# Merging the last two half pieces of the batch into one full piece, and moving the last tile's PSUM accumulators

A Trainium2 kernel in raw Bass, reviewed for correctness before it was run.

## The reference

~~~python
import numpy as np
import jax
import jax.numpy as jnp
def _softmax(x, axis=-1):
    return jax.nn.softmax(x, axis=axis)
def _gelu(x):
    return jax.nn.gelu(x, approximate=True)
def _silu(x):
    return jax.nn.silu(x)
def _sigmoid(x):
    return jax.nn.sigmoid(x)
def _layernorm(x, axis=-1, eps=1e-05):
    m = jnp.mean(x, axis=axis, keepdims=True)
    v = jnp.var(x, axis=axis, keepdims=True)
    return (x - m) / jnp.sqrt(v + eps)
def _scatter_add(tgt, idx, src, axis=0):
    return tgt.at[idx].add(src)
def _segment_sum(src, seg, n):
    return jax.ops.segment_sum(src, seg, n)
kernel_name = 'mk_dlrm_tower_d1_rec_r8_90fccf'
def setup_inputs(seed: int=0):
    np.random.seed(seed)
    _w = jnp.asarray
    def _rec_inputs():
        import jax
        import jax.numpy as jnp
        _tk = jax.random.key(seed)
        ids = jnp.stack([jax.random.randint(jax.random.fold_in(_tk, 200 + f), (512,), 0, v, jnp.int32) for f, v in enumerate([1250, 1000, 1250, 1250, 12500, 1250, 125000, 1000, 12500, 1250, 1250, 1250, 12500, 1000, 12500, 12500, 1000, 12500, 1250, 1000, 1250, 1000, 12500, 1000, 1250, 1000])], axis=1)
        tbl_0 = 0.05 * jax.random.normal(jax.random.fold_in(_tk, 500 + 0), (1250, 128), jnp.float32)
        tbl_1 = 0.05 * jax.random.normal(jax.random.fold_in(_tk, 500 + 1), (1000, 128), jnp.float32)
        tbl_2 = 0.05 * jax.random.normal(jax.random.fold_in(_tk, 500 + 2), (1250, 128), jnp.float32)
        tbl_3 = 0.05 * jax.random.normal(jax.random.fold_in(_tk, 500 + 3), (1250, 128), jnp.float32)
        tbl_4 = 0.05 * jax.random.normal(jax.random.fold_in(_tk, 500 + 4), (12500, 128), jnp.float32)
        tbl_5 = 0.05 * jax.random.normal(jax.random.fold_in(_tk, 500 + 5), (1250, 128), jnp.float32)
        tbl_6 = 0.05 * jax.random.normal(jax.random.fold_in(_tk, 500 + 6), (125000, 128), jnp.float32)
        tbl_7 = 0.05 * jax.random.normal(jax.random.fold_in(_tk, 500 + 7), (1000, 128), jnp.float32)
        tbl_8 = 0.05 * jax.random.normal(jax.random.fold_in(_tk, 500 + 8), (12500, 128), jnp.float32)
        tbl_9 = 0.05 * jax.random.normal(jax.random.fold_in(_tk, 500 + 9), (1250, 128), jnp.float32)
        tbl_10 = 0.05 * jax.random.normal(jax.random.fold_in(_tk, 500 + 10), (1250, 128), jnp.float32)
        tbl_11 = 0.05 * jax.random.normal(jax.random.fold_in(_tk, 500 + 11), (1250, 128), jnp.float32)
        tbl_12 = 0.05 * jax.random.normal(jax.random.fold_in(_tk, 500 + 12), (12500, 128), jnp.float32)
        tbl_13 = 0.05 * jax.random.normal(jax.random.fold_in(_tk, 500 + 13), (1000, 128), jnp.float32)
        tbl_14 = 0.05 * jax.random.normal(jax.random.fold_in(_tk, 500 + 14), (12500, 128), jnp.float32)
        tbl_15 = 0.05 * jax.random.normal(jax.random.fold_in(_tk, 500 + 15), (12500, 128), jnp.float32)
        tbl_16 = 0.05 * jax.random.normal(jax.random.fold_in(_tk, 500 + 16), (1000, 128), jnp.float32)
        tbl_17 = 0.05 * jax.random.normal(jax.random.fold_in(_tk, 500 + 17), (12500, 128), jnp.float32)
        tbl_18 = 0.05 * jax.random.normal(jax.random.fold_in(_tk, 500 + 18), (1250, 128), jnp.float32)
        tbl_19 = 0.05 * jax.random.normal(jax.random.fold_in(_tk, 500 + 19), (1000, 128), jnp.float32)
        tbl_20 = 0.05 * jax.random.normal(jax.random.fold_in(_tk, 500 + 20), (1250, 128), jnp.float32)
        tbl_21 = 0.05 * jax.random.normal(jax.random.fold_in(_tk, 500 + 21), (1000, 128), jnp.float32)
        tbl_22 = 0.05 * jax.random.normal(jax.random.fold_in(_tk, 500 + 22), (12500, 128), jnp.float32)
        tbl_23 = 0.05 * jax.random.normal(jax.random.fold_in(_tk, 500 + 23), (1000, 128), jnp.float32)
        tbl_24 = 0.05 * jax.random.normal(jax.random.fold_in(_tk, 500 + 24), (1250, 128), jnp.float32)
        tbl_25 = 0.05 * jax.random.normal(jax.random.fold_in(_tk, 500 + 25), (1000, 128), jnp.float32)
        _rk = jax.random.fold_in(_tk, 7)
        r_dense_features = -0.000520686 + 1.00062 * jax.random.normal(jax.random.fold_in(_rk, 101), (512, 128), jnp.float32)
        W_top1 = 0.0405887 * jax.random.normal(jax.random.fold_in(_tk, 801), (607, 512), jnp.float32)
        W_top2 = 0.0441942 * jax.random.normal(jax.random.fold_in(_tk, 802), (512, 256), jnp.float32)
        W_top3 = 0.0625 * jax.random.normal(jax.random.fold_in(_tk, 803), (256, 1), jnp.float32)
        b_top1 = jnp.zeros((512,), jnp.float32)
        b_top2 = jnp.zeros((256,), jnp.float32)
        return (r_dense_features, ids, tbl_0, tbl_1, tbl_2, tbl_3, tbl_4, tbl_5, tbl_6, tbl_7, tbl_8, tbl_9, tbl_10, tbl_11, tbl_12, tbl_13, tbl_14, tbl_15, tbl_16, tbl_17, tbl_18, tbl_19, tbl_20, tbl_21, tbl_22, tbl_23, tbl_24, tbl_25, W_top1, b_top1, W_top2, b_top2, W_top3)
    r_dense_features, ids, tbl_0, tbl_1, tbl_2, tbl_3, tbl_4, tbl_5, tbl_6, tbl_7, tbl_8, tbl_9, tbl_10, tbl_11, tbl_12, tbl_13, tbl_14, tbl_15, tbl_16, tbl_17, tbl_18, tbl_19, tbl_20, tbl_21, tbl_22, tbl_23, tbl_24, tbl_25, W_top1, b_top1, W_top2, b_top2, W_top3 = _rec_inputs()
    def _L0_rec_setup():
        import jax, jax.numpy as jnp
        import numpy as np
        NUM_SPARSE = 26
        EMBED_DIM = 128
        BATCH = 2048
        key = jax.random.key(seed)
        k1, k2 = jax.random.split(key)
        dense_features = jax.random.normal(k1, (BATCH, EMBED_DIM), dtype=jnp.float32)
        sparse_features = jax.random.normal(k2, (BATCH, NUM_SPARSE, EMBED_DIM), dtype=jnp.float32)
        return {'dense_features': dense_features, 'sparse_features': sparse_features}
    _L0_rec_all = _L0_rec_setup()
    _L0_rec_in = {k: v for k, v in _L0_rec_all.items() if k in ()}
    del _L0_rec_all
    return {'r_dense_features': r_dense_features, 'ids': ids, 'tbl_0': tbl_0, 'tbl_1': tbl_1, 'tbl_2': tbl_2, 'tbl_3': tbl_3, 'tbl_4': tbl_4, 'tbl_5': tbl_5, 'tbl_6': tbl_6, 'tbl_7': tbl_7, 'tbl_8': tbl_8, 'tbl_9': tbl_9, 'tbl_10': tbl_10, 'tbl_11': tbl_11, 'tbl_12': tbl_12, 'tbl_13': tbl_13, 'tbl_14': tbl_14, 'tbl_15': tbl_15, 'tbl_16': tbl_16, 'tbl_17': tbl_17, 'tbl_18': tbl_18, 'tbl_19': tbl_19, 'tbl_20': tbl_20, 'tbl_21': tbl_21, 'tbl_22': tbl_22, 'tbl_23': tbl_23, 'tbl_24': tbl_24, 'tbl_25': tbl_25, 'W_top1': W_top1, 'b_top1': b_top1, 'W_top2': W_top2, 'b_top2': b_top2, 'W_top3': W_top3}
def reference(r_dense_features, ids, tbl_0, tbl_1, tbl_2, tbl_3, tbl_4, tbl_5, tbl_6, tbl_7, tbl_8, tbl_9, tbl_10, tbl_11, tbl_12, tbl_13, tbl_14, tbl_15, tbl_16, tbl_17, tbl_18, tbl_19, tbl_20, tbl_21, tbl_22, tbl_23, tbl_24, tbl_25, W_top1, b_top1, W_top2, b_top2, W_top3):
    import jax
    import jax.numpy as jnp
    def _L0_rec_ref(dense_features, sparse_features):
        import jax, jax.numpy as jnp
        import numpy as np
        NUM_SPARSE = 26
        EMBED_DIM = 128
        BATCH = 2048
        F = NUM_SPARSE + 1
        combined = jnp.concatenate([dense_features[:, None, :], sparse_features], axis=1)
        interactions = jnp.einsum('bfd,bgd->bfg', combined, combined)
        iu, ju = jnp.triu_indices(F, k=1)
        interactions_flat = interactions[:, iu, ju]
        return jnp.concatenate([dense_features, interactions_flat], axis=1)
    e = jnp.stack([tbl_0[ids[:, 0]], tbl_1[ids[:, 1]], tbl_2[ids[:, 2]], tbl_3[ids[:, 3]], tbl_4[ids[:, 4]], tbl_5[ids[:, 5]], tbl_6[ids[:, 6]], tbl_7[ids[:, 7]], tbl_8[ids[:, 8]], tbl_9[ids[:, 9]], tbl_10[ids[:, 10]], tbl_11[ids[:, 11]], tbl_12[ids[:, 12]], tbl_13[ids[:, 13]], tbl_14[ids[:, 14]], tbl_15[ids[:, 15]], tbl_16[ids[:, 16]], tbl_17[ids[:, 17]], tbl_18[ids[:, 18]], tbl_19[ids[:, 19]], tbl_20[ids[:, 20]], tbl_21[ids[:, 21]], tbl_22[ids[:, 22]], tbl_23[ids[:, 23]], tbl_24[ids[:, 24]], tbl_25[ids[:, 25]]], axis=1)
    z = _L0_rec_ref(r_dense_features, e)
    z = z.reshape(z.shape[0], -1)
    h = jnp.concatenate([z, r_dense_features], axis=1)
    h = jnp.maximum(h @ W_top1 + b_top1, 0.0)
    h = jnp.maximum(h @ W_top2 + b_top2, 0.0)
    y = h @ W_top3
    return y
_drawn_inputs = setup_inputs
def setup_inputs(seed=0):
    import zlib
    import numpy as np
    out = dict(_drawn_inputs(seed))
    spreads = {'b_top1': (0.0, 0.1), 'b_top2': (0.0, 0.1)}
    factors = {}
    for name, (base, spread) in spreads.items():
        noise = np.random.default_rng([zlib.crc32(name.encode()), seed]).standard_normal(out[name].shape)
        drawn = base * np.exp(spread * noise) if base else spread * noise
        out[name] = jnp.asarray(drawn.astype(out[name].dtype))
    for name, factor in factors.items():
        out[name] = (out[name] * factor).astype(out[name].dtype)
    return out
~~~

## The kernel before

This version passed the check below.

~~~python
from contextlib import ExitStack
import numpy as np
import concourse.bass as bass
from concourse import mybir
F32 = mybir.dt.float32
F32R = mybir.dt.float32r
I32 = mybir.dt.int32
I16 = mybir.dt.int16
ALU = mybir.AluOpType
ACT = mybir.ActivationFunctionType
TABLES = 26
FEATURES = TABLES + 1
SLOTS = 32
COLUMNS = 14
PAIR_PARTS = 4
HOT_GROUPS = ((0,), (2, 3), (1, 7), (13, 16), (19, 21), (23, 25))
GROUP_PARTS = (10, 10, 8, 8, 8, 8)
HOT = tuple(i for group in HOT_GROUPS for i in group)
HOT_PARTS = tuple(parts for group, parts in zip(HOT_GROUPS, GROUP_PARTS) for i in group)
GATHERED = tuple(i for i in range(TABLES) if i not in HOT)
PIECE_PARTS = 4
def group_cuts(g):
    if g == 0:
        return ((0, 2), (2, 4), (6, 4))
    return tuple((c, min(PIECE_PARTS, GROUP_PARTS[g] - c)) for c in range(0, GROUP_PARTS[g], PIECE_PARTS))
PIECES_HOT = [(g, t, c, count) for g in range(len(HOT_GROUPS)) for c, count in group_cuts(g) for t in range(len(HOT_GROUPS[g]))]
PARTS = [(g, c) for g in range(len(HOT_GROUPS)) for c in range(GROUP_PARTS[g])]
UNIT, BLOCK = 32, 64
TOGETHER = 4
UNITS_PER_TILE = 4
GROUPS = 3
SINGLE = len(GATHERED) - GROUPS * TOGETHER
PASSES = 1 + UNITS_PER_TILE
GATHERS = SINGLE + UNITS_PER_TILE * GROUPS
TURN_BEHIND = {(1, 4): 0, (1, 9): 1, (2, 3): 2, (2, 7): 3, (3, 3): 4, (3, 7): 5, (4, 3): 6, (4, 7): 7, (5, 3): 8, (5, 7): 9}
LOW_BEHIND = ((0, 1), (0, 3), (0, 5), (0, 7), (0, 9), (1, 0), (1, 2), (1, 4), (1, 5), (1, 7), (1, 9), (2, 0), (2, 2), (2, 5), (2, 7), (3, 0), (3, 2), (3, 5), (3, 7), (4, 0), (4, 2), (4, 5), (4, 7), (5, 0), (5, 2))
WARM = (4, 3)
FEATURE_OF = (0, *(1 + i for i in HOT), *(1 + i for i in GATHERED))
def pair_places():
    for k in range(4):
        for g in range(SLOTS):
            for i in range(PAIR_PARTS):
                c = 4 * i + k
                if g >= FEATURES or c >= COLUMNS:
                    yield 32 * k + g, i, None, False
                elif c + 1 <= g <= c + 13:
                    yield 32 * k + g, i, (c, g), False
                elif c + COLUMNS < FEATURES and g != c + COLUMNS:
                    yield 32 * k + g, i, (min(g, c + COLUMNS), max(g, c + COLUMNS)), True
                else:
                    yield 32 * k + g, i, None, False
FREE_ROWS = ((27, 5, 0, 4), (59, 5, 0, 4), (91, 5, 0, 3), (64, 64, 3, 1), (123, 5, 0, 3))
def dense_places():
    return [(p, i) for row, rows, part, parts in FREE_ROWS for i in range(part, part + parts) for p in range(row, row + rows)]
def pieces():
    whole = [(n * BLOCK, BLOCK) for n in range(7)]
    return whole + [(7 * BLOCK, UNIT), (7 * BLOCK + UNIT, UNIT)]
PIECES = pieces()
def sample_order():
    return [first + (2 * h + a) * (size // 4) + q for first, size in PIECES for q in range(size // 4) for a in range(2) for h in range(2)]
def pieces_through(sample):
    return sum(first + count <= sample for first, count in PIECES)
def pass_of(u):
    return PASSES * (u // UNITS_PER_TILE) + 1 + u % UNITS_PER_TILE
def dlrm_program(nc, ids, gathered_tables, hot_ids, hot_tables, dense_t, dense_f, w_pairs, w_dense, w2, columns, last_rows, late_rows, y):
    dim, batch = dense_f.shape
    P = 128
    tiles, units, blocks = batch // P, batch // UNIT, batch // BLOCK
    tile_blocks, quads = P // BLOCK, BLOCK // 4
    hidden1, hidden2 = w_pairs.shape[2], w2.shape[1]
    n1, n2 = hidden1 // P, hidden2 // P
    n_hot, n_groups, n_pieces = len(HOT), len(HOT_GROUPS), len(PIECES_HOT)
    piece_ring, ids_ring, rows_ring, hot_ring = 8, 3, 9, 8
    passes = tiles * PASSES
    widest = max(GROUPS, SINGLE)
    assert hidden1 == 512 and 1 + n_hot + len(GATHERED) == FEATURES
    with ExitStack() as ctx:
        def sbuf(name, shape, dt=F32):
            return ctx.enter_context(nc.sbuf_tensor(name, shape, dt))
        def psum(name, shape):
            return ctx.enter_context(nc.psum_tensor(name, shape, F32))
        def sem(name):
            return ctx.enter_context(nc.semaphore(name))
        ids_sb = sbuf("ids_sb", [P, tiles + 1, GATHERS], I32)
        row_at = sbuf("row_at", [P, tiles, GATHERS], I32)
        rows = sbuf("rows", [P, rows_ring, widest, dim])
        dense_sb = sbuf("dense_sb", [P, batch])
        features_t = sbuf("features_t", [P, batch // 2, SLOTS, 2])
        pairs = sbuf("pairs", [P, 2, 2, PAIR_PARTS, P])
        late_sb = sbuf("late_sb", [P, PAIR_PARTS], I32)
        w_pairs_sb = sbuf("w_pairs_sb", [P, PAIR_PARTS, hidden1])
        w_dense_sb = sbuf("w_dense_sb", [P, 2, hidden1])
        w2_sb = sbuf("w2_sb", [P, n1, hidden2])
        b1_sb = sbuf("b1_sb", [P, n1])
        last_rows_sb = sbuf("last_rows_sb", [P, 2, hidden2])
        hidden1_t = sbuf("hidden1_t", [P, n1, P])
        biased2 = sbuf("biased2", [P, hidden2])
        weighed2 = sbuf("weighed2", [P, 2, hidden2])
        ones = sbuf("ones", [1, P])
        y_columns = sbuf("y_columns", [P, tiles])
        y_rows = sbuf("y_rows", [tiles, P])
        ident = sbuf("ident", [P, P])
        row_ids = sbuf("row_ids", [P, 2, max(GROUP_PARTS)])
        hot_ids_sb = sbuf("hot_ids_sb", [P, ids_ring, 2, batch], I16)
        table_sb = sbuf("table_sb", [P, piece_ring, PIECE_PARTS * dim])
        table_hi = sbuf("table_hi", [P, piece_ring, PIECE_PARTS * dim], F32R)
        table_lo = sbuf("table_lo", [P, piece_ring, PIECE_PARTS * dim], F32R)
        one_hot = sbuf("one_hot", [P, hot_ring, 2, batch], F32R)
        turn_ps = psum("turn_ps", [P, 2, 512])
        gram_ps = psum("gram_ps", [P, 2, quads, 2 * SLOTS])
        layer1_ps = psum("layer1_ps", [P, 512])
        layer2_ps = psum("layer2_ps", [P, 512])
        first_ids_in, ids_in, dense_in, rows_found = sem("first_ids_in"), sem("ids_in"), sem("dense_in"), sem("rows_found")
        hot_ids_in = [sem(f"hot_ids_in{g}") for g in range(n_groups)]
        piece_in = [sem(f"piece_in{q}") for q in range(n_pieces)]
        weights_in, pair_weights_in, dense_weights_in = sem("weights_in"), sem("pair_weights_in"), sem("dense_weights_in")
        w_summed, w_joined = sem("w_summed"), sem("w_joined")
        slots_zeroed, pairs_zeroed = sem("slots_zeroed"), sem("pairs_zeroed")
        ones_made = sem("ones_made")
        ident_zeroed, ident_made, row_ids_made = sem("ident_zeroed"), sem("ident_made"), sem("row_ids_made")
        hi_made, hi_banked, lo_made, one_hot_made = sem("hi_made"), sem("hi_banked"), sem("lo_made"), sem("one_hot_made")
        part_used, hot_placed, last_placed = sem("part_used"), sem("hot_placed"), sem("last_placed")
        dense_joined = [sem(f"dense_joined{t}") for t in range(tiles)]
        rows_in = [sem(f"rows_in{p}") for p in range(passes)]
        last_rows_in = sem("last_rows_in")
        turned, placed = sem("turned"), sem("placed")
        dense_placed = sem("dense_placed")
        gram_done, pairs_act, pairs_dve, folded = sem("gram_done"), sem("pairs_act"), sem("pairs_dve"), sem("folded")
        layer1_done, layer1_out = sem("layer1_done"), sem("layer1_out")
        layer2_done, layer2_biased = sem("layer2_done"), sem("layer2_biased")
        y_out, y_turned, y_copied, y_stored = sem("y_out"), sem("y_turned"), sem("y_copied"), sem("y_stored")
        n_other_loads = 4
        n_w_runs = sum(d == 0 or dense_places()[d - 1] != (p - 1, i) for d, (p, i) in enumerate(dense_places()[:dim]))
        first_gathered = 1 + n_hot
        def samples_of(p):
            t, h = p // PASSES, p % PASSES - 1
            return (t * P, P) if h < 0 else (t * P + h * UNIT, UNIT)
        def gathers_of(p):
            return SINGLE if p % PASSES == 0 else GROUPS
        def tables_of(p):
            return SINGLE if p % PASSES == 0 else GROUPS * TOGETHER
        def pass_columns(p):
            first, size = samples_of(p)
            at = first_gathered if size == P else first_gathered + SINGLE
            return features_t[:, first // 2:(first + size) // 2, at:at + tables_of(p), :]
        def turned_pass(p):
            first, size = samples_of(p)
            return turn_ps[:, p % 2, 0:tables_of(p) * size].rearrange("p (s b two) -> p b s two", two=2, b=size // 2)
        last_turned = turn_ps[:, passes % 2, 0:UNIT * TOGETHER]
        def pair_block(n, j, k):
            count = len(range(k, COLUMNS, 4))
            first, size = PIECES[n]
            nq = size // 4
            b = first % P + nq * j
            at = FEATURES * (j % 2)
            src = gram_ps[32 * j:32 * j + FEATURES, n % 2, 0:nq, at:at + 2 * COLUMNS].rearrange("p q (h c) -> p h c q", h=2)
            return pairs[32 * k:32 * k + FEATURES, first // P % 2, :, 0:count, b:b + nq], src[:, :, k:k + 4 * (count - 1) + 1:4, :]
        def quadrants_of_act(n):
            return (0,) if n == 7 else (0, 1)
        def hot_bank(g, t):
            return gram_ps[:, g % 2, t * quads // 2:(t + 1) * quads // 2, :].rearrange("p q c -> p (q c)")
        hi_banks = [layer1_ps[:, :], layer2_ps[:, :]]
        def row_id(g, c):
            return row_ids[:, int(GROUP_PARTS[g] != GROUP_PARTS[-1]), c:c + 1]
        def tables_through(g):
            return sum(len(group) for group in HOT_GROUPS[:g + 1])
        def hot_table(g, t):
            return tables_through(g) - len(HOT_GROUPS[g]) + t
        def parts_through(g, c):
            return PARTS.index((g, c)) + 1
        def piece_uses(q):
            g, t, first, count = PIECES_HOT[q]
            return parts_through(g, first + count - 1)
        def pieces_of(g):
            return [q for q, piece in enumerate(PIECES_HOT) if piece[0] == g]
        def piece_columns(of, q, c=None):
            g, t, first, count = PIECES_HOT[q]
            span = slice(0, count * dim) if c is None else slice((c - first) * dim, (c - first + 1) * dim)
            return of[:, q % piece_ring, span]
        def piece_with(g, t, c):
            return [q for q, (pg, pt, first, count) in enumerate(PIECES_HOT) if (pg, pt) == (g, t) and first <= c < first + count][0]
        def one_hot_at(g, c):
            return one_hot[:, PARTS.index((g, c)) % hot_ring, :, :]
        layer1_at = [layer1_ps[:, m * P:(m + 1) * P] for m in range(n1)]
        layer2_at = [layer2_ps[:, h * hidden2:(h + 1) * hidden2] for h in range(2)]
        spare = gram_ps[:, 1, quads // 2:quads // 2 + 2, :].rearrange("p q c -> p (q c)")
        last_layer1_at = [layer1_ps[:, 0:P], turn_ps[:, 0, 0:P], turn_ps[:, 1, 0:P], spare]
        y_rows_at = layer1_ps[0:tiles, P:2 * P]
        def piece_in_memory(q):
            g, t, first, count = PIECES_HOT[q]
            at = (sum(HOT_PARTS[:hot_table(g, t)]) + first) * dim
            return hot_tables[:, at:at + count * dim]
        with nc.Block() as block:
            @block.sync
            def _(sp):
                def load_hot_ids(g):
                    first, size = hot_table(g, 0), len(HOT_GROUPS[g])
                    if g >= ids_ring:
                        sp.wait_ge(one_hot_made, parts_through(g - ids_ring, GROUP_PARTS[g - ids_ring] - 1))
                    sp.dma_start(hot_ids_sb[:, g % ids_ring, 0:size, :], hot_ids[:, first:first + size, :]).then_inc(hot_ids_in[g], 16)
                def load_piece(q):
                    if q >= piece_ring:
                        sp.wait_ge(lo_made, q - piece_ring + 1)
                    sp.dma_start(piece_columns(table_sb, q), piece_in_memory(q)).then_inc(piece_in[q], 16)
                sp.dma_start(ids_sb[:, 0:2, :], ids[:, 0:2, :]).then_inc(first_ids_in, 16)
                for q in pieces_of(0):
                    load_piece(q)
                for g in range(1, n_groups):
                    load_hot_ids(g)
                    for q in pieces_of(g):
                        load_piece(q)
                    if g == 1:
                        sp.dma_start(ids_sb[:, 2:, :], ids[:, 2:, :]).then_inc(ids_in, 16)
                    if g == 3:
                        sp.dma_start(w_dense_sb[:, :, :], w_dense).then_inc(dense_weights_in, 16)
                        sp.dma_start(dense_sb[:, :], dense_f).then_inc(dense_in, 16)
                        sp.dma_start(w_pairs_sb[:, :, :], w_pairs).then_inc(pair_weights_in, 16)
                sp.dma_start(w2_sb[:, :, :], w2.rearrange("(c p) n -> p c n", p=P)).then_inc(weights_in, 16)
                sp.dma_start(last_rows_sb[:, :, :], last_rows.broadcast_to([P, 2, hidden2])).then_inc(weights_in, 16)
                sp.dma_start(b1_sb[:, :], columns).then_inc(weights_in, 16)
                sp.dma_start(late_sb[:, :], late_rows).then_inc(weights_in, 16)
                def join_dense(t):
                    at = 0
                    for row, rows_, part, parts in FREE_ROWS:
                        sp.dma_start(pairs[row:row + rows_, t % 2, 0, part:part + parts, :],
                                     dense_t[at:at + rows_ * parts, t * P:(t + 1) * P].rearrange("(i r) b -> r i b", i=parts)
                                     ).then_inc(dense_joined[t], 16)
                        at += rows_ * parts
                sp.wait_ge(w_summed, 1)
                sp.wait_ge(pair_weights_in, 16)
                for d, (p, i) in enumerate(dense_places()[:dim]):
                    if d == 0 or dense_places()[d - 1] != (p - 1, i):
                        run = 1
                        while d + run < dim and dense_places()[d + run] == (p + run, i):
                            run += 1
                        sp.dma_start(w_pairs_sb[p:p + run, i, :], w_dense_sb[d:d + run, 0, :]).then_inc(w_joined, 16)
                sp.wait_ge(pairs_zeroed, 1)
                join_dense(0)
                join_dense(1)
                for t in range(tiles - 2):
                    sp.wait_ge(layer1_done, (t + 1) * n1)
                    join_dense(t + 2)
                sp.wait_ge(y_copied, 1)
                sp.dma_start(y.rearrange("(t p) o -> t (p o)", p=P), y_rows[:, :]).then_inc(y_stored, 16)
                sp.wait_ge(y_stored, 16)
            @block.gpsimd
            def _(pool):
                nc.gpsimd.memset(ident[:, :], 0.0).then_inc(ident_zeroed, 1)
                for kind, parts in enumerate((GROUP_PARTS[-1], max(GROUP_PARTS))):
                    nc.gpsimd.iota(row_ids[:, kind, 0:parts], pattern=[[1, parts]], base=0, channel_multiplier=parts,
                                   allow_small_or_imprecise_dtypes=True).then_inc(row_ids_made, 1)
                pool.wait_ge(ident_zeroed, 1)
                nc.gpsimd.affine_select(out=ident[:, :], in_=ident[:, :], compare_op=ALU.not_equal, fill=1.0,
                                        base=0, pattern=[[-1, P]], channel_multiplier=1).then_inc(ident_made, 1)
                nc.gpsimd.memset(features_t[:, batch // 4:, FEATURES:SLOTS, :], 0.0).then_inc(slots_zeroed, 1)
                nc.gpsimd.memset(pairs[:, :, 1, :, :], 0.0).then_inc(pairs_zeroed, 1)
                for t in range(tiles):
                    pool.wait_ge(rows_found, 1 + min(t, 1))
                    for h in range(PASSES):
                        p = PASSES * t + h
                        if p >= rows_ring:
                            pool.wait_ge(turned, p - rows_ring + 1)
                        for m in range(gathers_of(p)):
                            at = m if h == 0 else SINGLE + (h - 1) * GROUPS + m
                            pool.indirect_dma_start(rows[:, p % rows_ring, m, :], None, gathered_tables,
                                                    bass.IndirectOffsetOnAxis(ap=row_at[:, t, at:at + 1], axis=0)
                                                    ).then_inc(last_rows_in if t == tiles - 1 and at == GATHERS - 1
                                                               else rows_in[p], 16)
            @block.scalar
            def _(act):
                act.dma_start(hot_ids_sb[:, 0, 0:1, :], hot_ids[:, 0:1, :]).then_inc(hot_ids_in[0], 16)
                def place_pass(p):
                    act.wait_ge(turned, p + 1)
                    act.copy(pass_columns(p), turned_pass(p)).then_inc(placed, 1)
                def place_last_pass():
                    p, most = passes - 1, TOGETHER * (GROUPS - 1)
                    act.wait_ge(turned, p + 1)
                    act.copy(pass_columns(p)[:, :, 0:most, :], turned_pass(p)[:, :, 0:most, :]).then_inc(placed, 1)
                    act.wait_ge(turned, p + 2)
                    act.copy(pass_columns(p)[:, :, most:, :], last_turned.rearrange("p (s b two) -> p b s two", two=2, s=TOGETHER)).then_inc(placed, 1)
                def split(these):
                    for q in these:
                        act.wait_ge(piece_in[q], 16)
                        if q >= piece_ring:
                            act.wait_ge(part_used, piece_uses(q - piece_ring))
                        nc.scalar.activation(piece_columns(table_hi, q), piece_columns(table_sb, q), ACT.Copy).then_inc(hi_made, 1)
                    for q in these:
                        if q >= 2:
                            act.wait_ge(lo_made, q - 1)
                        act.wait_ge(hi_made, q + 1)
                        nc.scalar.activation(hi_banks[q % 2][:, 0:PIECES_HOT[q][3] * dim], piece_columns(table_hi, q).bitcast(F32),
                                             ACT.Copy).then_inc(hi_banked, 1)
                def place_hot(g):
                    act.wait_ge(part_used, parts_through(g, GROUP_PARTS[g] - 1))
                    for first, end in ((0, BLOCK), (BLOCK, batch)) if g == n_groups - 1 else ((0, batch),):
                        for t in range(1 if g == n_groups - 1 else len(HOT_GROUPS[g])):
                            act.copy(features_t[:, first // 2:end // 2, 1 + hot_table(g, t), :],
                                     hot_bank(g, t)[:, first:end].rearrange("p (b two) -> p b two", two=2)).then_inc(hot_placed, 1)
                turn_in = {place: p for place, p in TURN_BEHIND.items()}
                for q in pieces_of(0):
                    split([q])
                split(pieces_of(1)[0:2])
                split(pieces_of(1)[2:4])
                place_hot(0)
                split(pieces_of(1)[4:])
                split(pieces_of(2)[:2])
                place_pass(turn_in[1, 4])
                split(pieces_of(2)[2:])
                place_pass(turn_in[1, 9])
                split(pieces_of(3)[:2])
                for g in range(2, n_groups):
                    place_hot(g - 1)
                    if g + 1 < n_groups:
                        split(pieces_of(g + 1)[2:])
                    if (g, 3) in turn_in:
                        place_pass(turn_in[g, 3])
                    if g + 2 < n_groups:
                        split(pieces_of(g + 2)[:2])
                    if g == n_groups - 1:
                        place_hot(g)
                    place_pass(turn_in[g, 7])
                def pairs_of_act(n, quadrants=(0, 1)):
                    act.wait_ge(gram_done, n + 1)
                    for j in quadrants:
                        for k in range(4):
                            last = act.copy(*pair_block(n, j, k))
                    if j == quadrants_of_act(n)[-1]:
                        last.then_inc(pairs_act, 1)
                def layer1_relu(t, at):
                    if t >= 1:
                        act.wait_ge(layer2_done, t)
                    for m in range(n1):
                        if t < tiles - 1:
                            act.wait_ge(layer1_done, (t + 1) * n1)
                        else:
                            act.wait_ge(layer1_done, t * n1 + m + 1)
                        nc.scalar.activation(hidden1_t[:, m, :], at[m], ACT.Relu, bias=b1_sb[:, m:m + 1]).then_inc(layer1_out, 1)
                act.wait_ge(weights_in, 16 * n_other_loads)
                act.wait_ge(pairs_zeroed, 1)
                pairs_of_act(0)
                pairs_of_act(1)
                place_pass(PASSES * 2)
                place_pass(pass_of(8))
                pairs_of_act(2)
                place_pass(pass_of(9))
                pairs_of_act(3)
                layer1_relu(0, layer1_at)
                place_pass(pass_of(10))
                pairs_of_act(4)
                place_pass(pass_of(11))
                layer1_relu(1, layer1_at)
                place_pass(PASSES * 3)
                pairs_of_act(5, (0,))
                place_pass(pass_of(12))
                place_pass(pass_of(13))
                pairs_of_act(5, (1,))
                pairs_of_act(6, (0,))
                place_pass(pass_of(14))
                pairs_of_act(6, (1,))
                pairs_of_act(7, (0,))
                place_last_pass()
                layer1_relu(2, layer1_at)
                pairs_of_act(8)
                layer1_relu(tiles - 1, last_layer1_at)
                act.wait_ge(y_turned, 1)
                act.copy(y_rows[:, :], y_rows_at).then_inc(y_copied, 1)
            @block.vector
            def _(dve):
                nc.vector.memset(features_t[:, 0:batch // 4, FEATURES:SLOTS, :], 0.0).then_inc(slots_zeroed, 1)
                nc.vector.memset(ones[:, :], 1.0).then_inc(ones_made, 1)
                dve.wait_ge(first_ids_in, 16)
                nc.vector.tensor_tensor(row_at[:, 0, :], ids_sb[:, 1, :], ids_sb[:, 0, :], ALU.add).then_inc(rows_found, 1)
                dve.wait_ge(row_ids_made, 2)
                def find_other_rows():
                    dve.wait_ge(ids_in, 16)
                    starts = ids_sb[:, 0:1, :].broadcast_to([P, tiles - 1, GATHERS])
                    nc.vector.tensor_tensor(row_at[:, 1:, :], ids_sb[:, 2:, :], starts, ALU.add).then_inc(rows_found, 1)
                def low_part(q):
                    dve.wait_ge(hi_banked, q + 1)
                    if q >= piece_ring:
                        dve.wait_ge(part_used, piece_uses(q - piece_ring))
                    nc.vector.tensor_tensor(piece_columns(table_lo, q), piece_columns(table_sb, q),
                                            hi_banks[q % 2][:, 0:PIECES_HOT[q][3] * dim], ALU.subtract).then_inc(lo_made, 1)
                def one_hot_part(g, c):
                    size = len(HOT_GROUPS[g])
                    if c == 0:
                        dve.wait_ge(hot_ids_in[g], 16)
                    if parts_through(g, c) > hot_ring:
                        dve.wait_ge(part_used, parts_through(g, c) - hot_ring)
                    nc.vector.tensor_scalar(one_hot_at(g, c)[:, 0:size, :], hot_ids_sb[:, g % ids_ring, 0:size, :], row_id(g, c),
                                            None, ALU.is_equal).then_inc(one_hot_made, 1)
                def sum_dense_weights():
                    dve.wait_ge(dense_weights_in, 16)
                    nc.vector.tensor_tensor(w_dense_sb[:, 0, :], w_dense_sb[:, 0, :], w_dense_sb[:, 1, :], ALU.add).then_inc(w_summed, 1)
                for g in range(n_groups):
                    for c in range(GROUP_PARTS[g]):
                        one_hot_part(g, c)
                        if (g, c) in LOW_BEHIND:
                            low_part(LOW_BEHIND.index((g, c)))
                        if (g, c) == (1, 8):
                            find_other_rows()
                        if (g, c) == (4, 1):
                            sum_dense_weights()
                dve.wait_ge(dense_in, 16)
                nc.vector.tensor_copy(features_t[:, :, 0, :], dense_sb[:, :].rearrange("p (b two) -> p b two", two=2)).then_inc(dense_placed, 1)
                dve.wait_ge(part_used, len(PARTS))
                for first, end in ((0, BLOCK), (BLOCK, batch)):
                    nc.vector.tensor_copy(features_t[:, first // 2:end // 2, n_hot, :],
                                          hot_bank(n_groups - 1, 1)[:, first:end].rearrange("p (b two) -> p b two", two=2)).then_inc(last_placed, 1)
                def pairs_of_dve(n):
                    dve.wait_ge(gram_done, n + 1)
                    for j in [j for j in range(4) if j not in quadrants_of_act(n)]:
                        for k in range(4):
                            last = nc.vector.tensor_copy(*pair_block(n, j, k))
                    last.then_inc(pairs_dve, 1)
                def fold(n):
                    dve.wait_ge(pairs_act, n + 1)
                    dve.wait_ge(pairs_dve, n + 1)
                    first, size = PIECES[n]
                    dve.wait_ge(dense_joined[first // P], 16 * len(FREE_ROWS))
                    b = first % P
                    both = pairs[:, first // P % 2, :, :, b:b + size]
                    late = late_sb[:, :].rearrange("p (i o) -> p i o", o=1).broadcast_to([P, PAIR_PARTS, size])
                    nc.vector.copy_predicated(both[:, 0], late, both[:, 1]).then_inc(folded, 1)
                def score(t):
                    dve.wait_ge(layer2_done, t + 1)
                    biased = layer2_at[t % 2]
                    if t < tiles - 1:
                        nc.vector.tensor_tensor(biased2[:, :], layer2_at[t % 2], last_rows_sb[:, 0, :], ALU.add).then_inc(layer2_biased, 1)
                        dve.wait_ge(layer2_biased, t + 1)
                        biased = biased2[:, :]
                    nc.vector.scalar_tensor_tensor(weighed2[:, t % 2, :], biased, 0.0, last_rows_sb[:, 1, :], ALU.max, ALU.mult,
                                                   accum_out=y_columns[:, t:t + 1]).then_inc(y_out, 1)
                dve.wait_ge(weights_in, 16 * n_other_loads)
                dve.wait_ge(pairs_zeroed, 1)
                pairs_of_dve(0)
                pairs_of_dve(1)
                fold(0)
                fold(1)
                pairs_of_dve(2)
                fold(2)
                pairs_of_dve(3)
                fold(3)
                pairs_of_dve(4)
                fold(4)
                score(0)
                pairs_of_dve(5)
                fold(5)
                score(1)
                pairs_of_dve(6)
                pairs_of_dve(7)
                fold(6)
                fold(7)
                pairs_of_dve(8)
                fold(8)
                score(2)
                score(3)
            @block.tensor
            def _(pe):
                def turn_pass(p):
                    if p >= 2:
                        pe.wait_ge(placed, p - 1)
                    pe.wait_ge(rows_in[p], 16 * gathers_of(p))
                    for m in range(gathers_of(p)):
                        last = nc.tensor.transpose(turn_ps[:, p % 2, m * P:(m + 1) * P], rows[:, p % rows_ring, m, :], ident[:, :])
                    last.then_inc(turned, 1)
                def turn_last_pass():
                    p = passes - 1
                    pe.wait_ge(placed, p - 1)
                    pe.wait_ge(rows_in[p], 16 * (GROUPS - 1))
                    for m in range(GROUPS - 1):
                        last = nc.tensor.transpose(turn_ps[:, p % 2, m * P:(m + 1) * P], rows[:, p % rows_ring, m, :], ident[:, :])
                    last.then_inc(turned, 1)
                    pe.wait_ge(placed, p)
                    pe.wait_ge(last_rows_in, 16)
                    nc.tensor.transpose(last_turned, rows[:, p % rows_ring, GROUPS - 1, :], ident[:, :]).then_inc(turned, 1)
                def products(n):
                    first, size = PIECES[n]
                    if n < 2:
                        pe.wait_ge(slots_zeroed, 2)
                        pe.wait_ge(dense_placed, 1)
                        pe.wait_ge(hot_placed, n_hot - 1 + n)
                        pe.wait_ge(last_placed, 1 + n)
                    pe.wait_ge(placed, pass_of((first + size) // UNIT - 1) + 1 + (first + size == batch))
                    if n >= 2:
                        pe.wait_ge(pairs_act, n - 1)
                        pe.wait_ge(pairs_dve, n - 1)
                    for q in range(size // 4):
                        for h in range(2):
                            two = first // 2 + 2 * q
                            last = nc.tensor.matmul(gram_ps[64 * h:64 * h + SLOTS + FEATURES, n % 2, q, 0:2 * FEATURES],
                                                    features_t[:, two:two + 2, :, h].rearrange("p a s -> p (a s)")[:, 0:SLOTS + FEATURES],
                                                    features_t[:, two:two + 2, 0:FEATURES, h], start=True, stop=True)
                    last.then_inc(gram_done, 1)
                def layer1_pairs(t, m, at):
                    pe.wait_ge(folded, pieces_through((t + 1) * P))
                    for i in range(PAIR_PARTS):
                        last = nc.tensor.matmul(at[m], w_pairs_sb[:, i, m * P:(m + 1) * P], pairs[:, t % 2, 0, i, :],
                                                start=(i == 0), stop=(i == PAIR_PARTS - 1))
                    last.then_inc(layer1_done, 1)
                def layer1(t, parts):
                    if t >= 1:
                        pe.wait_ge(layer1_out, t * n1)
                    for m in parts:
                        layer1_pairs(t, m, layer1_at)
                def layer2(t):
                    if t >= 1:
                        pe.wait_ge(layer2_biased, t)
                    for i in range(n1):
                        if t == tiles - 1:
                            pe.wait_ge(layer1_out, t * n1 + i + 1)
                        elif i == 0:
                            pe.wait_ge(layer1_out, (t + 1) * n1)
                        last = nc.tensor.matmul(layer2_at[t % 2], hidden1_t[:, i, :], w2_sb[:, i, :],
                                                start=(i == 0 and t < tiles - 1), stop=(i == n1 - 1))
                    last.then_inc(layer2_done, 1)
                def last_bias():
                    pe.wait_ge(layer2_biased, tiles - 1)
                    pe.wait_ge(weights_in, 16 * n_other_loads)
                    pe.wait_ge(ones_made, 1)
                    nc.tensor.matmul(layer2_at[(tiles - 1) % 2], ones[:, :], last_rows_sb[0:1, 0, :], start=True, stop=False)
                pe.wait_ge(ident_made, 1)
                for copies in WARM:
                    idents = ident[:, :].rearrange("p (o c) -> p o c", o=1).broadcast_to([P, copies, P])
                    nc.tensor.matmul(turn_ps[:, 1, 0:copies * P], ident[:, :], idents, start=True, stop=True)
                for g, c in PARTS:
                    if c == 0 and g >= 2:
                        pe.wait_ge(hot_placed, tables_through(g - 2))
                    pe.wait_ge(one_hot_made, parts_through(g, c))
                    for t in range(len(HOT_GROUPS[g])):
                        q = piece_with(g, t, c)
                        if c == PIECES_HOT[q][2]:
                            pe.wait_ge(hi_made, q + 1)
                            pe.wait_ge(lo_made, q + 1)
                        nc.tensor.matmul(hot_bank(g, t), piece_columns(table_hi, q, c), one_hot_at(g, c)[:, t, :],
                                         start=(c == 0), stop=False)
                        last = nc.tensor.matmul(hot_bank(g, t), piece_columns(table_lo, q, c), one_hot_at(g, c)[:, t, :],
                                                start=False, stop=(c == GROUP_PARTS[g] - 1))
                    last.then_inc(part_used, 1)
                    if (g, c) in TURN_BEHIND:
                        turn_pass(TURN_BEHIND[g, c])
                products(0)
                products(1)
                turn_pass(PASSES * 2)
                turn_pass(pass_of(8))
                products(2)
                turn_pass(pass_of(9))
                products(3)
                pe.wait_ge(w_joined, 16 * n_w_runs)
                layer1(0, (0, 1, 2, 3))
                turn_pass(pass_of(10))
                products(4)
                layer2(0)
                turn_pass(pass_of(11))
                layer1(1, (0, 1, 2, 3))
                turn_pass(PASSES * 3)
                products(5)
                turn_pass(pass_of(12))
                turn_pass(pass_of(13))
                layer2(1)
                products(6)
                turn_pass(pass_of(14))
                layer1(2, (0,))
                products(7)
                layer1(2, (1, 2))
                turn_last_pass()
                layer1(2, (3,))
                products(8)
                layer2(2)
                for m in range(n1):
                    layer1_pairs(tiles - 1, m, last_layer1_at)
                last_bias()
                layer2(tiles - 1)
                pe.wait_ge(y_out, tiles)
                nc.tensor.transpose(y_rows_at, y_columns[:, :], ident[:, :]).then_inc(y_turned, 1)
def kernel(**inputs):
    import numpy as _np
    import concourse.bacc as _bacc
    from concourse import mybir as _mybir
    from concourse.bass_utils import run_bass_kernel_spmd as _run
    nc = _bacc.Bacc("TRN2", target_bir_lowering=False, num_devices=1)
    arrays = {}
    def give(name, a):
        a = _np.ascontiguousarray(a)
        arrays[f"in_{name}"] = a
        return nc.dram_tensor(f"in_{name}", a.shape, _mybir.dt.from_np(a.dtype), kind="ExternalInput").ap()
    w1 = _np.asarray(inputs["W_top1"])
    dim = inputs["r_dense_features"].shape[1]
    pair_row = {}
    for a in range(FEATURES):
        for b in range(a + 1, FEATURES):
            pair_row[a, b] = dim + len(pair_row)
    w_pairs = _np.zeros((128, PAIR_PARTS, w1.shape[1]), w1.dtype)
    late_rows = _np.zeros((128, PAIR_PARTS), _np.int32)
    for p, i, pair, late in pair_places():
        late_rows[p, i] = late
        if pair is not None:
            w_pairs[p, i] = w1[pair_row[tuple(sorted(FEATURE_OF[s] for s in pair))]]
    w_dense = _np.stack([w1[:dim], w1[dim + len(pair_row):]], axis=1)
    dense = _np.asarray(inputs["r_dense_features"])
    dense_t = _np.zeros((len(dense_places()), dense.shape[0]), dense.dtype)
    dense_t[:dim] = dense.T
    order = sample_order()
    columns = _np.asarray(inputs["b_top1"]).reshape(-1, 128).T
    last_rows = _np.stack([_np.asarray(inputs[n]).reshape(-1) for n in ("b_top2", "W_top3")])[None]
    tables = [_np.asarray(inputs[f"tbl_{i}"]) for i in range(TABLES)]
    ids = _np.asarray(inputs["ids"])[order]
    single = ids[:, list(GATHERED[:SINGLE])].reshape(-1, 128, SINGLE).transpose(1, 0, 2)
    by_unit = ids[:, list(GATHERED[SINGLE:])].reshape(-1, UNITS_PER_TILE, UNIT, GROUPS, TOGETHER)
    by_unit = by_unit.transpose(4, 2, 0, 1, 3).reshape(128, -1, UNITS_PER_TILE * GROUPS)
    starts = _np.cumsum([0] + [tables[i].shape[0] for i in GATHERED])[:-1].astype(_np.int32)
    single_starts = _np.tile(starts[None, :SINGLE], (128, 1))
    unit_starts = _np.tile(_np.repeat(starts[SINGLE:].reshape(GROUPS, TOGETHER).T, UNIT, axis=0), UNITS_PER_TILE)
    table_starts = _np.concatenate([single_starts, unit_starts], axis=1).astype(_np.int32)
    low_halves = _np.ascontiguousarray(ids.T[list(HOT)]).view(_np.int16)[:, ::2]
    hot_tables = []
    for i, parts in zip(HOT, HOT_PARTS):
        padded = _np.zeros((128 * parts, dim), w1.dtype)
        padded[:tables[i].shape[0]] = tables[i]
        hot_tables.append(padded.reshape(128, parts * dim))
    args = [
        give("ids", _np.concatenate([table_starts[:, None], _np.concatenate([single, by_unit], axis=2)], axis=1)),
        give("gathered_tables", _np.concatenate([tables[i] for i in GATHERED])),
        give("hot_ids", _np.broadcast_to(low_halves, (128, *low_halves.shape))),
        give("hot_tables", _np.concatenate(hot_tables, axis=1)),
        give("dense_t", dense_t),
        give("dense_f", dense[order].T),
        give("w_pairs", w_pairs),
        give("w_dense", w_dense),
        give("w2", inputs["W_top2"]),
        give("columns", columns),
        give("last_rows", last_rows),
        give("late_rows", late_rows),
    ]
    y = nc.dram_tensor("y", (inputs["ids"].shape[0], 1), _mybir.dt.float32, kind="ExternalOutput").ap()
    dlrm_program(nc, *args, y)
    r = _run(nc, [arrays], core_ids=[0])
    return r.results[0]["y"]
~~~

## The change

The batch is cut into eight equal pieces of 64 samples instead of seven of 64 and two of 32, so the tail runs one round of products, pair copies and fold fewer. The last tile's second layer gets its own accumulator in the half of `gram_ps` that piece 6 has released. Its bias matmul can then be issued before the last fold, without waiting for tile 2's biased sum to leave `layer2_ps`. The spare layer-1 accumulator moves to the same released half, and the ScalarE, VectorE and TensorE sequences are reordered to match.

~~~diff
--- before.py
+++ after.py
@@ -51,12 +51,9 @@
                     yield 32 * k + g, i, None, False
 FREE_ROWS = ((27, 5, 0, 4), (59, 5, 0, 4), (91, 5, 0, 3), (64, 64, 3, 1), (123, 5, 0, 3))
 def dense_places():
     return [(p, i) for row, rows, part, parts in FREE_ROWS for i in range(part, part + parts) for p in range(row, row + rows)]
-def pieces():
-    whole = [(n * BLOCK, BLOCK) for n in range(7)]
-    return whole + [(7 * BLOCK, UNIT), (7 * BLOCK + UNIT, UNIT)]
-PIECES = pieces()
+PIECES = [(n * BLOCK, BLOCK) for n in range(8)]
 def sample_order():
     return [first + (2 * h + a) * (size // 4) + q for first, size in PIECES for q in range(size // 4) for a in range(2) for h in range(2)]
 def pieces_through(sample):
     return sum(first + count <= sample for first, count in PIECES)
@@ -181,10 +178,11 @@
             return [q for q, (pg, pt, first, count) in enumerate(PIECES_HOT) if (pg, pt) == (g, t) and first <= c < first + count][0]
         def one_hot_at(g, c):
             return one_hot[:, PARTS.index((g, c)) % hot_ring, :, :]
         layer1_at = [layer1_ps[:, m * P:(m + 1) * P] for m in range(n1)]
-        layer2_at = [layer2_ps[:, h * hidden2:(h + 1) * hidden2] for h in range(2)]
-        spare = gram_ps[:, 1, quads // 2:quads // 2 + 2, :].rearrange("p q c -> p (q c)")
+        last_layer2_at = gram_ps[:, 0, 0:hidden2 // (2 * SLOTS), :].rearrange("p q c -> p (q c)")
+        layer2_at = [layer2_ps[:, t % 2 * hidden2:(t % 2 + 1) * hidden2] for t in range(tiles - 1)] + [last_layer2_at]
+        spare = gram_ps[:, 0, quads // 2:quads // 2 + 2, :].rearrange("p q c -> p (q c)")
         last_layer1_at = [layer1_ps[:, 0:P], turn_ps[:, 0, 0:P], turn_ps[:, 1, 0:P], spare]
         y_rows_at = layer1_ps[0:tiles, P:2 * P]
         def piece_in_memory(q):
             g, t, first, count = PIECES_HOT[q]
@@ -356,12 +354,11 @@
                 pairs_of_act(5, (1,))
                 pairs_of_act(6, (0,))
                 place_pass(pass_of(14))
                 pairs_of_act(6, (1,))
-                pairs_of_act(7, (0,))
                 place_last_pass()
                 layer1_relu(2, layer1_at)
-                pairs_of_act(8)
+                pairs_of_act(7)
                 layer1_relu(tiles - 1, last_layer1_at)
                 act.wait_ge(y_turned, 1)
                 act.copy(y_rows[:, :], y_rows_at).then_inc(y_copied, 1)
             @block.vector
@@ -423,11 +420,11 @@
                     late = late_sb[:, :].rearrange("p (i o) -> p i o", o=1).broadcast_to([P, PAIR_PARTS, size])
                     nc.vector.copy_predicated(both[:, 0], late, both[:, 1]).then_inc(folded, 1)
                 def score(t):
                     dve.wait_ge(layer2_done, t + 1)
-                    biased = layer2_at[t % 2]
+                    biased = layer2_at[t]
                     if t < tiles - 1:
-                        nc.vector.tensor_tensor(biased2[:, :], layer2_at[t % 2], last_rows_sb[:, 0, :], ALU.add).then_inc(layer2_biased, 1)
+                        nc.vector.tensor_tensor(biased2[:, :], layer2_at[t], last_rows_sb[:, 0, :], ALU.add).then_inc(layer2_biased, 1)
                         dve.wait_ge(layer2_biased, t + 1)
                         biased = biased2[:, :]
                     nc.vector.scalar_tensor_tensor(weighed2[:, t % 2, :], biased, 0.0, last_rows_sb[:, 1, :], ALU.max, ALU.mult,
                                                    accum_out=y_columns[:, t:t + 1]).then_inc(y_out, 1)
@@ -447,13 +444,11 @@
                 pairs_of_dve(5)
                 fold(5)
                 score(1)
                 pairs_of_dve(6)
+                fold(6)
                 pairs_of_dve(7)
-                fold(6)
                 fold(7)
-                pairs_of_dve(8)
-                fold(8)
                 score(2)
                 score(3)
             @block.tensor
             def _(pe):
@@ -503,23 +498,24 @@
                         pe.wait_ge(layer1_out, t * n1)
                     for m in parts:
                         layer1_pairs(t, m, layer1_at)
                 def layer2(t):
-                    if t >= 1:
+                    if 1 <= t < tiles - 1:
                         pe.wait_ge(layer2_biased, t)
                     for i in range(n1):
                         if t == tiles - 1:
                             pe.wait_ge(layer1_out, t * n1 + i + 1)
                         elif i == 0:
                             pe.wait_ge(layer1_out, (t + 1) * n1)
-                        last = nc.tensor.matmul(layer2_at[t % 2], hidden1_t[:, i, :], w2_sb[:, i, :],
+                        last = nc.tensor.matmul(layer2_at[t], hidden1_t[:, i, :], w2_sb[:, i, :],
                                                 start=(i == 0 and t < tiles - 1), stop=(i == n1 - 1))
                     last.then_inc(layer2_done, 1)
                 def last_bias():
-                    pe.wait_ge(layer2_biased, tiles - 1)
+                    pe.wait_ge(pairs_act, len(PIECES) - 1)
+                    pe.wait_ge(pairs_dve, len(PIECES) - 1)
                     pe.wait_ge(weights_in, 16 * n_other_loads)
                     pe.wait_ge(ones_made, 1)
-                    nc.tensor.matmul(layer2_at[(tiles - 1) % 2], ones[:, :], last_rows_sb[0:1, 0, :], start=True, stop=False)
+                    nc.tensor.matmul(last_layer2_at, ones[:, :], last_rows_sb[0:1, 0, :], start=True, stop=False)
                 pe.wait_ge(ident_made, 1)
                 for copies in WARM:
                     idents = ident[:, :].rearrange("p (o c) -> p o c", o=1).broadcast_to([P, copies, P])
                     nc.tensor.matmul(turn_ps[:, 1, 0:copies * P], ident[:, :], idents, start=True, stop=True)
@@ -559,18 +555,16 @@
                 turn_pass(pass_of(13))
                 layer2(1)
                 products(6)
                 turn_pass(pass_of(14))
-                layer1(2, (0,))
+                layer1(2, (0, 1))
+                turn_last_pass()
+                layer1(2, (2, 3))
                 products(7)
-                layer1(2, (1, 2))
-                turn_last_pass()
-                layer1(2, (3,))
-                products(8)
                 layer2(2)
+                last_bias()
                 for m in range(n1):
                     layer1_pairs(tiles - 1, m, last_layer1_at)
-                last_bias()
                 layer2(tiles - 1)
                 pe.wait_ge(y_out, tiles)
                 nc.tensor.transpose(y_rows_at, y_columns[:, :], ident[:, :]).then_inc(y_turned, 1)
 def kernel(**inputs):
~~~

## The check

The check is the build for the chip, then a run in the instruction-level simulator with its race detector on. The run must end, and the outputs must be finite and agree with the reference within bounds. The ways it can end:

A. it passes
B. a data race: two accesses to the same memory (SBUF, PSUM or DRAM) that nothing orders, a PSUM bank conflict among them
C. a semaphore race: a wait that different increments can meet, or an increment or clear that is not ordered with a wait and can change what the wait sees
D. deadlock or hang: instructions wait on each other for ever, whether the build finds the cycle, the simulator stops, or the run times out
E. NaN or inf turns up in an output or on the way
F. wrong values: finite, but they differ from the reference by more than the check allows
G. a read of memory that was never written or still holds another tile's data, or an access out of bounds
H. the build refuses the kernel: no space, an operand or instruction that the hardware rules do not allow, or a check of the builder such as low-precision accumulation
I. the chip stops the program with an error

## The review, before the run

**Who copies piece 7 (least trusted).** Piece 7 used to hold 32 samples, and ScalarE took only one quadrant of it. The helper that says so is not in the diff: `return (0,) if n == 7 else (0, 1)`. Piece 7 is now the full last piece.

ScalarE calls `pairs_of_act(7)` with the default `quadrants=(0, 1)`, so it copies j = 0 and j = 1. VectorE copies `[j for j in range(4) if j not in quadrants_of_act(n)]`, which is j = 1, 2, 3. Both engines therefore copy quadrant 1.

For j = 1, k = 0, `pair_block` gives nq = 16, b = 64 + 16 = 80 and at = 27. The source is `gram_ps[32:59, 1, 0:16, 27:55]`. The destination is `pairs[0:27, 1, :, 0:4, 80:96]`. The k = 1, 2, 3 blocks coincide in the same way.

The only common predecessor is `wait_ge(gram_done, n + 1)`. Neither engine waits for the other before writing, so four pairs of SBUF writes are unordered. That both write the same values does not order them.

Both engines also read the same banks in partitions 32-58. The Trainium skill's PSUM page counts read against read by two engines on one bank and quadrant as a collision. Before the change the quadrants were disjoint.

**Count of `pairs_act`.** The increment stands after the j loop: `if j == quadrants_of_act(n)[-1]:`. Pieces 0-4 give 5, the `(1,)` call of piece 5 gives 6, and that of piece 6 gives 7. For piece 7 the loop leaves j = 1, but `quadrants_of_act(7)[-1]` is 0, so nothing is added.

`fold(7)` waits for `pairs_act` ≥ 8, which never comes. VectorE then stops, `folded` stays at 7, and `layer1_pairs(3, …)` waits for 8. ScalarE waits in `layer1_relu(3)` and SP on `y_copied`. A run that went on past the double copy would hang here.

**Which comes first.** The duplicate copies start as soon as `gram_done` is 8. VectorE does j = 1 first and ScalarE does it after j = 0. The second write to a shared block is visible to the race detector before the engines run out of work. The hang would be reported first only if races were collected until the run ends.

**New accumulators.**
- `last_layer2_at` is `gram_ps[:, 0, 0:4, :]`, 256 columns in the first `gram_ps` bank. `spare` is `gram_ps[:, 0, 8:10, :]`, 128 columns in the second.
- Piece 7 uses index 1, the other two banks.
- Piece 6 was the last user of index 0. `last_bias` waits for `len(PIECES) - 1` = 7 on both `pairs_act` and `pairs_dve`, so its readers are done. Seven increments do arrive on each.
- `last_bias` uses `start=True` and `layer2(3)` continues with `start=False`. The layer-1 matmuls between them start groups in other banks, so the written-bits survive.

**Other order, found safe.**
- `layer2(2)` waits for `layer2_biased` ≥ 2, so tile 0's half of `layer2_ps` is free. `layer2(3)` no longer shares that bank.
- `turn_last_pass` waits for `placed` ≥ 18, then 19. ScalarE places pass 18 before that and brings `placed` to 21. `products(7)` waits for 19 + 1 + 1 = 21.
- `layer1(2, …)` needs `folded` ≥ 6, which folds 0-5 supply. `layer1_relu(2)` needs `layer1_done` = 12, issued before `products(7)`.
- `fold(6)` touches columns 0:64 of slot 1 and piece 7 columns 64:128, so moving that fold earlier is harmless.
- `dense_joined[3]` follows `layer1_done` ≥ 8 and does not depend on the tail.

**Layout and numerics.** `sample_order`, `pieces_through` and `pair_block` all read `PIECES`. Piece 7 has 16 quads, which fits `quads`. Arithmetic and dtypes are unchanged. No new unwritten region is read.

**Repair.** `quadrants_of_act` should return `(0, 1)` for every piece. That removes the double copy and restores the eighth increment.

Chances: A 1%, B 61%, C 2%, D 33%, E 0%, F 1%, G 1%, H 1%, I 0%.

Forecast: B.

## The result

The version failed with a data race.

~~~text
PsumBankConflict: PSUM bank conflict (core 0): Activation READ(gram_ps) and the earlier DVE READ(gram_ps) both use PSUM bank 4, partitions 32-63, and nothing orders them: the earlier instruction is DVE instruction #156 and engine Activation is only synchronized with DVE instructions through #141. Two engines may not access one 2048-byte PSUM bank within the same 32-partition quadrant at the same time, reads included and whether or not their bytes overlap (here partitions 32-58 on DVE and 32-58 on Activation): the bank is one single-ported RAM per partition and the hardware does not arbitrate. On trn2 the NEFF runs to completion and NRT reports TRAINIUM_NC_ERROR_TYPE_PSUM_COLLISION (NRT_EXEC_COMPLETED_WITH_ERR, code 1004), a colliding read can return corrupted data and a colliding Activation or DVE write is mostly dropped; measured for every pairing of a PE write, an Activation read or write and a DVE read or write in one block, clean across quadrants and across banks. Order the two with a semaphore wait, or put them on different banks. (neuron-cc's scheduler fences such pairs, in a pass concourse does not run; Tile serializes the accesses to each PSUM bank.)
Prior Instruction I-964 : DVE TensorCopy out=[dt.float32@pairs_set+197712:[[2048, 27], [512, 2], [128, 3], [1, 16]]] in=[dt.float32@gram_ps_set+66590:[[2048, 27], [14, 2], [4, 3], [64, 16]]] 
Current Instruction I-659 : ACT TensorCopy out=[dt.float32@pairs_set+1104:[[2048, 27], [128, 8], [1, 16]]] in=[dt.float32@gram_ps_set+66587:[[2048, 27], [14, 2], [4, 4], [64, 16]]] 
~~~

## The repair

A later version passed the same check. Against the failing version:

~~~diff
--- before.py
+++ after.py
@@ -153,7 +153,7 @@
             src = gram_ps[32 * j:32 * j + FEATURES, n % 2, 0:nq, at:at + 2 * COLUMNS].rearrange("p q (h c) -> p h c q", h=2)
             return pairs[32 * k:32 * k + FEATURES, first // P % 2, :, 0:count, b:b + nq], src[:, :, k:k + 4 * (count - 1) + 1:4, :]
         def quadrants_of_act(n):
-            return (0,) if n == 7 else (0, 1)
+            return (0, 1)
         def hot_bank(g, t):
             return gram_ps[:, g % 2, t * quads // 2:(t + 1) * quads // 2, :].rearrange("p q c -> p (q c)")
         hi_banks = [layer1_ps[:, :], layer2_ps[:, :]]
~~~

## Why

**The fault.** The change makes piece 7 a full piece of 64 samples, and ScalarE now copies it with `pairs_of_act(7)`, whose default is `quadrants=(0, 1)`. The helper that tells VectorE what is left was not changed: `return (0,) if n == 7 else (0, 1)`. That line matched the earlier `pairs_of_act(7, (0,))`.

VectorE takes `[j for j in range(4) if j not in quadrants_of_act(n)]`, which for n = 7 is j = 1, 2, 3. Quadrant 1, partitions 32-58 of `gram_ps`, is therefore copied by both engines.

**The message in numbers.** A `gram_ps` partition is 2048 elements.
- The VectorE operand starts at 66590 = 32·2048 + 1024 + 30. That is partition 32, index 1 (7 % 2), column 27 + 3, so j = 1, k = 3. Its three columns per half fit `count` for k = 3.
- The ScalarE operand starts at 66587 = 32·2048 + 1024 + 27, so j = 1, k = 0.
- The destinations agree. 1104 = 1024 + 80 is slot 1, column 80, at partition 0. 197712 is the same place plus 96·2048, which is partition 96.

`turn_ps` fills banks 0-1 and `gram_ps` banks 2-5, so the first half of index 1 is bank 4, as reported. These two copies write different partitions of `pairs`. What the tool objects to is the two PSUM reads.

**Why nothing orders them.** Both engines wait for `gram_done` ≥ 8. What ScalarE knows of VectorE at that point comes through TensorE, which had waited for `folded` ≥ 6 in `layer1(2, …)`, hence through `fold(5)`.

After `fold(5)` VectorE issues `score(1)` (2), `pairs_of_dve(6)` (8), `fold(6)` (1) and the four j = 1 copies. That is 15 instructions, the distance from #141 to #156, if waits are not numbered. `fold(6)` makes VectorE wait for ScalarE's earlier copies, but no wait makes ScalarE's j = 1 copies wait for VectorE's j = 1 copies.

**A second consequence, not run in isolation.** `pairs_of_act(7)` leaves its loop with j = 1, while `quadrants_of_act(7)[-1]` is 0, so it adds nothing to `pairs_act`. The counter stays at 7. Later on VectorE `fold(7)` waits for 8, and only that ScalarE call could have supplied the eighth. The kernel would then have stopped.

**The repair.** The single line `return (0, 1)` leaves VectorE j = 2, 3 and ScalarE j = 0, 1. The engines then read different quadrants and write different 16-column ranges of `pairs`. The test against `[-1]` becomes 1 == 1, so the eighth increment arrives. The split calls for pieces 5 and 6 still add one each, on their `(1,)` half.

This cures the fault, because the duplicate accesses are gone rather than hidden. The repaired version passed with nothing else altered, so the new accumulators in `gram_ps`, the earlier `last_bias()` and the reordered tail were not at fault.

**Not settled.** The run stopped at the bank conflict. Whether the checker would also have reported the duplicate writes to `pairs` is not shown, and neither is the hang.

## On a chip

Yes. The PSUM page of the Trainium skill records that ScalarE and VectorE reads of one bank and quadrant that overlap in time raise `PSUM_COLLISION` and mostly return wrong data, and the tool message says that a colliding read can return corrupted data. Nothing in the code orders the two, but whether they would meet in time on a chip is not shown. By the code, the missing eighth `pairs_act` increment would also leave `fold(7)` waiting for ever, though no run shows that.

## The review in hindsight

The review found the cause and chose the right letter. The deciding step was to look outside the diff at `return (0,) if n == 7 else (0, 1)` and list what each engine does for piece 7: ScalarE j = 0 and 1, VectorE j = 1, 2, 3. It also worked out the missing increment, and asked which consequence shows first rather than settling on the hang.

One point is weaker. It argued the order of events from the duplicate writes, which are unordered by the code but are not what was reported: "The second write to a shared block is visible to the race detector". It treated the read collision as an addition. The message names the reads, between ScalarE's k = 0 and VectorE's k = 3, whose destinations do not overlap at all. Since a bank conflict counts per bank and quadrant, any j = 1 copy of piece 7 on one engine conflicts with any unordered j = 1 copy of it on the other, whichever k they carry.

## What to carry to other kernels

When the number or size of loop pieces changes, search the whole kernel for tests against a literal piece index, such as `n == 7`, including helpers the diff does not touch. Where one engine takes an explicit share and another takes the complement from a helper, list both shares for every piece and check that they are disjoint and complete. Check the increment condition for each call as well, and count the semaphore up to its last wait. In PSUM, compare shares by bank and 32-partition quadrant, with reads against reads included.
